# A change to a kernel

A Trainium2 kernel in Tile for eight cores. Each change is traced through the code before it is run; then its result is given, and at the end why.

## The inputs

From the reference program:

~~~python
kernel_name = 'mk_seq_preln_d1_jaxref_r8_60cff7'
_drawn_inputs = setup_float32
def setup_float32(seed: int=0):
    np.random.seed(seed)
    _w = jnp.asarray
    def _L0_attn_setup():
        import jax, jax.numpy as jnp
        import numpy as np
        D_MODEL, D_STATE, BATCH, SEQ_LEN = (128, 64, 4, 512)
        key = jax.random.key(0)
        k1, k2, k3, k4 = jax.random.split(key, 4)
        x = jax.random.normal(k1, (BATCH, SEQ_LEN, D_MODEL), dtype=jnp.float32)
        A = jax.random.normal(k2, (D_STATE, D_STATE), dtype=jnp.float32) * 0.01
        B = jax.random.normal(k3, (D_STATE, D_MODEL), dtype=jnp.float32) * 0.01
        C = jax.random.normal(k4, (D_MODEL, D_STATE), dtype=jnp.float32) * 0.01
        D = jnp.ones((D_MODEL,), dtype=jnp.float32)
        return {'x': x, 'A': A, 'B': B, 'C': C, 'D': D}
    _L0_attn_in = _L0_attn_setup()
    def _L0_ffn_setup():
        import jax, jax.numpy as jnp
        import numpy as np
        B, S, H, F, E = (1, 256, 128, 256, 8)
        def _swiglu(x, wg, wu, wd):
            return jax.nn.silu(x @ wg.T) * (x @ wu.T) @ wd.T
        key = jax.random.key(0)
        ks = jax.random.split(key, 8)
        sc = 1.0 / np.sqrt(H)
        scf = 1.0 / np.sqrt(F)
        return {'hidden_states': jax.random.normal(ks[0], (B, S, H), jnp.float32), 'gate_w': jax.random.normal(ks[1], (E, H), jnp.float32) * sc, 'shared_gate': jax.random.normal(ks[2], (F, H), jnp.float32) * sc, 'shared_up': jax.random.normal(ks[3], (F, H), jnp.float32) * sc, 'shared_down': jax.random.normal(ks[4], (H, F), jnp.float32) * scf, 'r_gate': jax.random.normal(ks[5], (E, F, H), jnp.float32) * sc, 'r_up': jax.random.normal(ks[6], (E, F, H), jnp.float32) * sc, 'r_down': jax.random.normal(ks[7], (E, H, F), jnp.float32) * scf}
    _L0_ffn_in = _L0_ffn_setup()
    _d = {'L0_attn_x': _L0_attn_in['x'], 'L0_attn_A': _L0_attn_in['A'], 'L0_attn_B': _L0_attn_in['B'], 'L0_attn_C': _L0_attn_in['C'], 'L0_attn_D': _L0_attn_in['D'], 'L0_ffn_gate_w': _L0_ffn_in['gate_w'], 'L0_ffn_shared_gate': _L0_ffn_in['shared_gate'], 'L0_ffn_shared_up': _L0_ffn_in['shared_up'], 'L0_ffn_shared_down': _L0_ffn_in['shared_down'], 'L0_ffn_r_gate': _L0_ffn_in['r_gate'], 'L0_ffn_r_up': _L0_ffn_in['r_up'], 'L0_ffn_r_down': _L0_ffn_in['r_down']}
    _x0 = _d['L0_attn_x']
    _d['L0_attn_x'] = jax.random.normal(jax.random.fold_in(jax.random.key(0), 1), (16, 512, 128), dtype=_x0.dtype)
    del _x0
    return _d
def setup_float32(seed=0):
    import zlib
    import numpy as np
    out = dict(_drawn_inputs(seed))
    spreads = {'L0_attn_D': (1.0, 0.2)}
    factors = {'L0_attn_A': 35.827, 'L0_attn_B': 4.788, 'L0_attn_C': 4.686}
    for name, (base, spread) in spreads.items():
        noise = np.random.default_rng([zlib.crc32(name.encode()), seed]).standard_normal(out[name].shape)
        drawn = base * np.exp(spread * noise) if base else spread * noise
        out[name] = jnp.asarray(drawn.astype(out[name].dtype))
    for name, factor in factors.items():
        out[name] = (out[name] * factor).astype(out[name].dtype)
    return out
def setup_inputs():
    return {k: jnp.asarray(v).astype(jnp.bfloat16) for k, v in setup_float32(0).items()}
~~~

## The kernel

This version passes the check below.

~~~python
from concourse import bass, mybir
from concourse.libnrt import (
    PhysicalAddress,
    get_dma_mask_from_physical,
    logical_to_physical_core_id,
)
BF = mybir.dt.bfloat16
F16 = mybir.dt.float16
F32 = mybir.dt.float32
I32 = mybir.dt.int32
AF = mybir.ActivationFunctionType
OP = mybir.AluOpType
AX = mybir.AxisListType
ET = mybir.EngineType
NE = 8
CAP = 64
CORES = 8
SHIFT = 319
BIG = 2048
def input_shard_spec():
    eight = ("core_a", "core_b", "hbm")
    four = ("core_b", "hbm")
    return {"L0_attn_x": (eight, None, None)} | {
        n: (four, None, None) for n in ("L0_ffn_r_gate", "L0_ffn_r_up", "L0_ffn_r_down")}
def phys_of(lg, node):
    return logical_to_physical_core_id(lg % 128, node, trn_type="TRN2")
def die_of(arm):
    rank = arm.logical % CORES
    base = arm.logical - rank
    first = rank - rank % 4
    return rank, base, first, [phys_of(base + first + i, arm.node_id_4) for i in range(4)]
def sent_by(arm):
    return sum(bin(get_dma_mask_from_physical(arm.pa.phys, to)).count("1") for to in die_of(arm)[3])
def kernel(tc, ins, outs):
    nc = tc.nc
    V, S, G, T, Y = nc.vector, nc.scalar, nc.gpsimd, nc.tensor, nc.sync
    x_in = ins["L0_attn_x"]
    out = outs[0]
    with (
        tc.sbuf_pool(name="sb", bufs=1) as sb,
        tc.tile_pool(name="psf", bufs=6, space=bass.MemoryType.PSUM) as psf,
        tc.tile_pool(name="psx", bufs=1, space=bass.MemoryType.PSUM) as psx,
        tc.sbuf_pool(name="rot", bufs=3) as rot,
    ):
        def st(name, shape, dt=BF):
            return sb.tile(shape, dt, name=name, tag=name)
        cnt = [0]
        def ps(dt=F32):
            cnt[0] += 1
            t = psf.tile([128, 512], F32, name=f"ps{cnt[0]}", tag="t")
            return t[:] if dt == F32 else t[:].bitcast(dt)
        x_sb = st("x_sb", [128, 2, 2, 2, 128])
        epst = st("epst", [128, 1], F32)
        G.memset(epst[:], 1e-5)
        warm = st("warm", [128, 1], F32)
        for k, q in ((0, Y), (1, S)):
            q.dma_start(
                out=x_sb[:, k].rearrange("p s j d -> p s (j d)"),
                in_=x_in[:, k * 256:(k + 1) * 256, :].rearrange("s (p j) d -> p s (j d)", j=2),
            )
        S.activation(warm[:], epst[:], AF.Sqrt, bias=epst[:], scale=1.0)
        own = st("own", [128, 2, 3, 256])
        for i, nm in enumerate(("L0_ffn_r_gate", "L0_ffn_r_up")):
            Y.dma_start(out=own[:, :, i], in_=ins[nm][:, :, :].rearrange("e (p j) h -> p e (j h)", j=2))
        Y.dma_start(out=own[:, :, 2], in_=ins["L0_ffn_r_down"][:, :, :].rearrange("e h f -> h e f"))
        Bn = st("Bn", [64, 128])
        Y.dma_start(out=Bn[:], in_=ins["L0_attn_B"][:, :])
        A = ins["L0_attn_A"]
        acol = st("acol", [128, 1])
        Y.dma_start(out=acol[:], in_=bass.AP(getattr(A, "tensor", A), 0, [[0, 2], [65, 64], [1, 1]]))
        Dcol = st("Dcol", [128, 1])
        Y.dma_start(out=Dcol[:], in_=ins["L0_attn_D"][:].rearrange("(p o) -> p o", o=1))
        C = ins["L0_attn_C"]
        Cn = st("Cn", [128, 128])
        Y.dma_start(out=Cn[:].rearrange("p (i c) -> p i c", i=2), in_=bass.AP(getattr(C, "tensor", C), 0, [[64, 128], [0, 2], [1, 64]]))
        gwn = st("gwn", [8, 128])
        Y.dma_start(out=gwn[:], in_=ins["L0_ffn_gate_w"][:, :])
        shr = st("shr", [128, 3, 256])
        for i, nm in enumerate(("L0_ffn_shared_gate", "L0_ffn_shared_up")):
            Y.dma_start(out=shr[:, i], in_=ins[nm][:, :].rearrange("(p j) h -> p (j h)", j=2))
        Y.dma_start(out=shr[:, 2], in_=ins["L0_ffn_shared_down"][:, :])
        mhalf = st("mhalf", [128, 4], F32)
        G.memset(mhalf[:], -0.5)
        ones = st("ones", [128, 128])
        G.memset(ones[:], 1.0)
        onesh = st("onesh", [128, 128], F16)
        G.memset(onesh[:], 1.0)
        CTb = st("CTb", [128, 2, 128])
        identb = st("identb", [128, 128], BF)
        G.affine_select(identb[:], ones[:], [[-1, 128]], OP.is_equal, 0.0, base=0, channel_multiplier=1)
        identh = st("identh", [128, 128], F16)
        G.affine_select(identh[:], onesh[:], [[-1, 128]], OP.is_equal, 0.0, base=0, channel_multiplier=1)
        us = st("us", [128, 128])
        w1 = st("w1", [128, 128])
        eoff = st("eoff", [128, 2, 8])
        ei = st("ei", [128, 2, 8], I32)
        iota = st("iota", [128, 8, CAP], F16)
        iota2 = st("iota2", [128, 8, CAP], F16)
        ioi = st("ioi", [128, 8, CAP], I32)
        npi = st("npi", [128, 1], I32)
        npm = st("npm", [128, 1], F32)
        def consts_late():
            G.memset(CTb[:], 0.0)
            G.affine_select(us[:], ones[:], [[1, 128]], OP.is_gt, 0.0, base=0, channel_multiplier=-1)
            G.affine_select(w1[:], us[:], [[-1, 128]], OP.not_equal, -float(BIG), base=0, channel_multiplier=1)
            G.iota(ei[:], [[0, 2], [256, 8]], base=0, channel_multiplier=0)
            G.tensor_copy(eoff[:], ei[:])
            G.iota(ioi[:], [[256, 8], [1, CAP]], base=-BIG, channel_multiplier=0)
            G.tensor_copy(iota[:], ioi[:])
            G.iota(npi[:], [[0, 1]], base=SHIFT, channel_multiplier=-1)
            G.tensor_copy(npm[:], npi[:])
            G.tensor_scalar(npm[64:128], npm[64:128], float(CAP - 256), None, OP.add)
        class LN:
            def __init__(self, nm, n, src, dst):
                self.n, self.src, self.dst = n, src, dst
                self.stt = st(nm + "st", [128, n, 6], F32)
                self.mv = st(nm + "mv", [128, n, 2], F32)
                self.std = st(nm + "std", [128, n], F32)
                self.rstd = st(nm + "rstd", [128, n], F32)
                self.nb = st(nm + "nb", [128, n], F32)
            def stats(self, *js):
                for j in js:
                    V.bn_stats(self.stt[:, j], self.src(j))
            def aggr(self):
                for j in range(self.n):
                    V.bn_aggr(self.mv[:, j], self.stt[:, j])
            def sqrt(self):
                S.activation(self.std[:], self.mv[:, :, 1], AF.Sqrt, bias=epst[:], scale=1.0)
            def recip(self, nb=True):
                V.reciprocal(self.rstd[:], self.std[:])
                if nb:
                    V.scalar_tensor_tensor(self.nb[:], self.mv[:, :, 0], -1.0, self.rstd[:], OP.mult, OP.mult)
            def rsqrt_pool(self):
                G.tensor_scalar(self.std[:], self.mv[:, :, 1], 1e-5, None, OP.add)
                G.tensor_tensor(self.rstd[:], self.std[:], mhalf[:, 0:self.n], OP.pow)
            def nbias_pool(self):
                G.tensor_tensor(self.nb[:], self.mv[:, :, 0], self.rstd[:], OP.mult)
                G.tensor_scalar(self.nb[:], self.nb[:], -1.0, None, OP.mult)
            def nbias(self):
                V.scalar_tensor_tensor(self.nb[:], self.mv[:, :, 0], -1.0, self.rstd[:], OP.mult, OP.mult)
            def apply(self, j, e):
                if e is S:
                    S.activation(self.dst(j), self.src(j), AF.Identity, bias=self.nb[:, j:j + 1], scale=self.rstd[:, j:j + 1])
                else:
                    e.tensor_scalar(self.dst(j), self.src(j), self.mv[:, j, 0:1], self.rstd[:, j:j + 1], OP.subtract, OP.mult)
        xn = st("xn", [128, 2, 4, 128])
        xnT = st("xnT", [128, 2, 2, 256])
        hT = st("hT", [128, 512])
        smallT = st("smallT", [128, 72])
        diagD = st("diagD", [128, 128])
        BT, gwT = smallT[:, 0:64], smallT[:, 64:72]
        X1 = [psx.tile([128, 512], F32, name=f"X1{s}", tag=f"X1{s}") for s in range(2)]
        x2n = st("x2n", [128, 2, 4, 128])
        x2nT = st("x2nT", [128, 2, 512])
        mine = [st(f"mine{i}", [128, 768]) for i in range(2)]
        Wsh = st("Wsh", [128, 768])
        WG = [st(f"WG{i}", [128, 4, 512]) for i in range(2)]
        WD = [st(f"WD{i}", [128, 4, 256]) for i in range(2)]
        def wgu(e, i, b):
            o = i * 256 + b * 128
            return Wsh[:, o:o + 128] if e == 8 else WG[e % 2][:, e // 2, o:o + 128]
        def wdn(e, b):
            o = b * 128
            return Wsh[:, 512 + o:640 + o] if e == 8 else WD[e % 2][:, e // 2, o:o + 128]
        Dc32 = st("Dc32", [128, 1], F32)
        def x1blk(k, m):
            return X1[k][:, m * 128:(m + 1) * 128]
        stp = {}
        def small_b():
            stp[0] = ps(BF)
            T.transpose(stp[0][:, 0:64], Bn[:], identb[0:64, 0:64])
        def small_b_ev():
            S.copy(BT, stp[0][:, 0:64])
        def small_d():
            G.tensor_copy(Dc32[:], Dcol[:])
            G.tensor_scalar(diagD[:], identb[:], Dc32[:, 0:1], None, OP.mult)
        def small_c():
            stp[1] = ps(BF)
            T.transpose(stp[1][:, 0:128], Cn[:], identb[:])
            T.transpose(stp[1][:, 128:136], gwn[:], identb[0:8, 0:8])
        def small_c_ev():
            S.copy(CTb[0:64, 0], stp[1][0:64, 0:128])
            S.copy(CTb[64:128, 1], stp[1][64:128, 0:128])
            S.copy(gwT, stp[1][:, 128:136])
        def x1_init(k):
            T.matmul(X1[k][:], identb[:], x_sb[:, k].rearrange("p s j d -> p (s j d)"), start=True, stop=False,
                     skip_group_check=True)
        xtp = {}
        def xn_T(k, s):
            tp = xtp[k, s] = ps(BF)
            for j in range(2):
                T.transpose(tp[:, j * 128:(j + 1) * 128], xn[:, k, 2 * s + j], identb[:])
        def xn_ev(k, s, e):
            (S.copy if e is S else V.tensor_copy)(xnT[:, k, s].rearrange("d (p j) -> d j p", j=2),
                                                  xtp[k, s][:, 0:256].rearrange("d (j p) -> d j p", j=2))
        bus = {}
        def bu(k):
            b = bus[k] = ps()
            for s in range(2):
                T.matmul(b[64 * s:64 * s + 64, 0:256], BT, xnT[:, k, s], start=True, stop=True)
        def scan(k, lo=0, hi=256):
            c = k * 256 + lo
            V.tensor_tensor_scan(hT[:, c:k * 256 + hi], acol[:, 0:1].to_broadcast([128, hi - lo]), bus[k][:, lo:hi],
                                 0.0 if c == 0 else hT[:, c - 1:c], OP.mult, OP.add)
        def dmm(k):
            for m in range(4):
                T.matmul(x1blk(k, m), xnT[:, k, m // 2].rearrange("d (p j) -> d j p", j=2)[:, m % 2], diagD[:],
                         start=False, stop=False, skip_group_check=True)
        def cmm(k):
            for j in range(2):
                T.matmul(X1[k][:].rearrange("p (s j d) -> p j s d", s=2, j=2)[:, j],
                         hT[:, k * 256:(k + 1) * 256].rearrange("c (p j) -> c j p", j=2)[:, j],
                         CTb[:], start=False, stop=False, skip_group_check=True)
        hots = st("hots", [128, 4, 2, 8])
        class R:
            def __init__(self, q):
                self.q, self.k, self.s = q, q // 2, q % 2
                self.slh = st(f"slh{q}", [128, 2], F16)
                self.slot = st(f"slot{q}", [128, 2], F32)
                self.sc = st(f"sc{q}", [128, 2], F32)
                self.oh = hots[:, q]
                self.mx = st(f"mx{q}", [128, 2], F32)
                self.th = st(f"th{q}", [128, 2], F32)
                self.srow = st(f"srow{q}", [128, 256], F16)
                self.P = st(f"P{q}", [128, 2, 8 * CAP])
                self.PT = st(f"PT{q}", [128, 4, 256])
        def x2_T(r):
            r.bank = ps()
            for j in range(2):
                T.transpose(r.bank.bitcast(BF)[:, j * 128:(j + 1) * 128], x2n[:, r.k, 2 * r.s + j], identb[:])
        def x2_ev(r, e=S):
            (S.copy if e is S else V.tensor_copy)(x2nT[:, r.k, r.s * 256:(r.s + 1) * 256], r.bank.bitcast(BF)[:, 0:256])
        def logits(r):
            for j in range(2):
                o = r.s * 256 + j * 128
                T.matmul(r.bank[:, 128 + j * 8:136 + j * 8], x2nT[:, r.k, o:o + 128], gwT, start=True, stop=True,
                         skip_group_check=True)
        def top(r):
            V.tensor_reduce(r.mx[:], r.bank[:, 128:144].rearrange("p (j e) -> p j e", j=2), AX.X, OP.max)
        def hot(r):
            V.tensor_tensor(r.oh, r.bank[:, 128:144].rearrange("p (j e) -> p j e", j=2),
                            r.mx[:].unsqueeze(2).to_broadcast([128, 2, 8]), OP.is_equal)
        def score(r):
            S.activation(r.th[:], r.mx[:], AF.Tanh, scale=0.5)
        def cums(r):
            r.cum = r.bank[:, 144:160].rearrange("p (j e) -> p j e", j=2)
            T.matmul(r.cum, identb[:], eoff[:], start=True, stop=False, skip_group_check=True)
            T.matmul(r.cum, w1[:], r.oh, start=False, stop=False, skip_group_check=True)
            T.matmul(r.cum[:, 1], ones[:], r.oh[:, 0], start=False, stop=True, skip_group_check=True)
        def slots(r):
            V.tensor_reduce(r.slot[:], r.cum, AX.X, OP.min)
        def slots_h(r, e):
            e.tensor_copy(r.slh[:], r.slot[:])
        def scores(r, e):
            e.tensor_scalar(r.sc[:], r.th[:], 0.5, 0.5, OP.mult, OP.add)
        full = st("full", [1, 1], I32)
        cnb = {}
        def counts():
            cnb[0] = ps()
            for j in range(2):
                T.matmul(cnb[0][0:1, 0:32], ones[:, 0:1], hots[:, :, j], start=(j == 0), stop=(j == 1), skip_group_check=True)
        def flag():
            V.tensor_reduce(full[:], cnb[0][0:1, 0:32], AX.X, OP.max)
        over = {}
        def load_flag():
            over["n"] = nc.values_load(full[0:1, 0:1], engines=[ET.PE, ET.DVE, ET.Activation, ET.Pool, ET.SP], min_val=0,
                                       max_val=256)
        def mkP(r, j, e=V, dst=None, iota=iota):
            e.tensor_scalar((dst or r.P)[:, j], iota[:].rearrange("p e r -> p (e r)"), r.slot[:, j:j + 1], r.sc[:, j:j + 1],
                            OP.is_equal, OP.mult)
        def srows(r, bank=None):
            r.srp = bank or ps()
            for j in range(2):
                T.matmul(r.srp[:, j * 128:(j + 1) * 128], r.slh[:, j:j + 1].to_broadcast([128, 128]), identh[:],
                         start=True, stop=True)
        def srow_ev(r):
            S.activation(r.srow[:], r.srp[:, 0:256], AF.Identity, bias=npm[:], scale=1.0)
        def mkPT(r, c, e=V, dst=None):
            e.tensor_scalar((dst or r.PT)[:, c], r.srow[:], float(512 * c - BIG + SHIFT), None, OP.is_equal)
        def idle(n):
            tp = ps()
            for _ in range(n):
                T.matmul(tp[:, 0:128], ones[:], ones[:], start=True, stop=True)
        wtp = {}
        def w_T(src, w):
            tp = wtp[w] = ps(BF)
            for i in range(2):
                for j in range(2):
                    o = i * 256 + j * 128
                    T.transpose(tp[:, o:o + 128], src[:, i, j * 128:(j + 1) * 128], identb[:])
            for j in range(2):
                o = 512 + j * 128
                T.transpose(tp[:, o:o + 128], src[:, 2].rearrange("d (q j) -> d j q", j=2)[:, j], identb[:])
        def w_ev(w, dst, lo, hi, e=S):
            (S.copy if e is S else V.tensor_copy)(dst[:, lo:hi], wtp[w][:, lo:hi])
        def share(W, lo, sem):
            for arm in tc.SwitchCoreId([ET.Pool], n=512):
                rank, base, first, peers = die_of(arm)
                for i in range(2):
                    for n in (1, 2, 3, 0):
                        to = peers[(rank + n) % 4]
                        pa = PhysicalAddress.from_phys(to)
                        cc.remote_dma(W[i][:, rank - first], mine[i][:, lo:lo + W[i].shape[2]], remote_sem=cc.sems[sem],
                                      pid=pa.pnc, routing_id=pa.rid, local_sem=cc.sems[6],
                                      dma_engine_mask=get_dma_mask_from_physical(arm.pa.phys, to))
                cc.wait_inc(cc.sems[sem], 2 * sent_by(arm), acquire=[w[:] for w in W])
        recv = [st(f"recv{q}", [128, 8, 256]) for q in range(4)]
        class F:
            o, bank, bank2, bank3, part = "", None, None, None, 4
            def __init__(self, q):
                self.q, self.k, self.s = q, q // 2, q % 2
                self.gu, self.rg, self.ra, self.yps = {}, {}, {}, {}
                self.P, self.PT = r[q].P, r[q].PT
        def gather(f, j):
            if j == 0:
                f.gp = f.bank or ps()
            T.matmul(f.gp, x2n[:, f.k, f.s * 2 + j], f.P[:, j], start=(j == 0), stop=(j == 1))
        def gather_ev(f):
            f.xs = rot.tile([128, 8 * CAP], BF, name=f"xs{f.q}", tag="xs" + f.o, bufs=4)
            S.copy(f.xs[:], f.gp)
        def sh_mm(f):
            f.sp = [ps(), ps()]
            for i in range(2):
                for b in range(2):
                    T.matmul(f.sp[i][:, b * 256:(b + 1) * 256], wgu(8, i, b),
                             x2nT[:, f.k, f.s * 256:(f.s + 1) * 256], start=True, stop=True)
        def sh_silu(f):
            f.sg = rot.tile([128, 512], BF, name=f"sg{f.q}", tag="sg", bufs=2)
            S.activation(f.sg[:], f.sp[0], AF.Silu)
        def sh_mul(f):
            f.sa = rot.tile([128, 512], BF, name=f"sa{f.q}", tag="sa", bufs=2)
            V.tensor_tensor(f.sa[:], f.sg[:], f.sp[1], OP.mult)
        def sh_dn(f):
            for j in range(2):
                for b in range(2):
                    T.matmul(x1blk(f.k, f.s * 2 + j), f.sa[:, b * 256 + j * 128:b * 256 + (j + 1) * 128], wdn(8, b),
                             start=False, stop=False, skip_group_check=True)
        def gu_mm(f, h, i):
            f.gu[h, i] = (f.bank if i == 0 else f.bank3) or ps()
            for e4 in range(4):
                e = 4 * h + e4
                for b in range(2):
                    o = (e4 * 2 + b) * CAP
                    T.matmul(f.gu[h, i][:, o:o + CAP], wgu(e, i, b), f.xs[:, e * CAP:(e + 1) * CAP], start=True, stop=True)
        def silu_table():
            S.activation(warm[:], epst[:], AF.Silu)
        def gu_silu(f, h):
            f.rg[h] = rot.tile([128, 512], BF, name=f"rg{f.q}{h}", tag="rg" + f.o, bufs=16)
            S.activation(f.rg[h][:], f.gu[h, 0], AF.Silu)
        def gu_mul(f, h):
            f.ra[h] = rot.tile([128, 512], BF, name=f"ra{f.q}{h}", tag="ra" + f.o, bufs=16)
            V.tensor_tensor(f.ra[h][:], f.rg[h][:], f.gu[h, 1], OP.mult)
        def dn_mm(f, h):
            if h == 0 or f.part == 2:
                f.yp = f.bank2 or ps()
            for c in (2 * h, 2 * h + 1):
                for b in range(2):
                    for e2 in range(2):
                        o = ((c % 2 * 2 + e2) * 2 + b) * CAP
                        T.matmul(f.yp[64 * e2:64 * e2 + 64, c * 128:(c + 1) * 128], f.ra[h][:, o:o + CAP],
                                 wdn(2 * c + e2, b), start=(b == 0), stop=(b == 1), skip_group_check=True)
            f.yps[2 * h // f.part] = f.yp
        def y_ev(f, h=0):
            if h == 0:
                f.y = rot.tile([128, 512], BF, name=f"y{f.q}", tag="y" + f.o, bufs=4)
            lo, hi = h * f.part * 128, (h + 1) * f.part * 128
            S.copy(f.y[:, lo:hi], f.yps[h][:, lo:hi])
        def ungather(f, h=0):
            for c in range(h * f.part, (h + 1) * f.part):
                for j in range(2):
                    T.matmul(x1blk(f.k, f.s * 2 + j), f.PT[:, c, j * 128:(j + 1) * 128], f.y[:, c * 128:(c + 1) * 128],
                             start=False, stop=(c == 3), skip_group_check=True)
        def fin(f):
            S.copy(recv[f.q][:, 0], X1[f.k][:, f.s * 256:(f.s + 1) * 256])
        def overflow():
            banks = ps(), ps(), ps()
            V.tensor_copy(iota2[:], iota[:])
            with tc.For_i(0, 256 // CAP - 1, 1):
                V.tensor_scalar(iota2[:], iota2[:], float(CAP), None, OP.add)
                for q in range(4):
                    V.tensor_scalar(r[q].srow[:], r[q].srow[:], -float(CAP), None, OP.add)
                    f = F(q)
                    f.o, f.q = "o", f"o{q}"
                    f.bank, f.bank2, f.bank3 = banks
                    f.P = rot.tile([128, 2, 8 * CAP], BF, name=f"Po{q}", tag="Po", bufs=1)
                    f.PT = rot.tile([128, 4, 256], BF, name=f"PTo{q}", tag="PTo", bufs=1)
                    for j in range(2):
                        mkP(r[q], j, V, f.P, iota2)
                    for c in range(4):
                        mkPT(r[q], c, V, f.PT)
                    for j in range(2):
                        gather(f, j)
                    gather_ev(f)
                    for h in range(2):
                        for i in range(2):
                            gu_mm(f, h, i)
                        gu_silu(f, h)
                        gu_mul(f, h)
                        dn_mm(f, h)
                    y_ev(f)
                    ungather(f)
        l1 = [LN(f"l1{k}", 4, lambda m, k=k: x_sb[:, k, m // 2, m % 2], lambda m, k=k: xn[:, k, m]) for k in range(2)]
        l2 = [LN(f"l2{q}", 2, lambda j, q=q: x1blk(q // 2, q % 2 * 2 + j), lambda j, q=q: x2n[:, q // 2, q % 2 * 2 + j])
              for q in range(4)]
        r = [R(q) for q in range(4)]
        f = [F(q) for q in range(4)]
        f[3].part = 2
        with tc.collective(replica_groups=[list(range(8))], shared_outs=[r[:] for r in recv] + [w[:] for w in WG + WD], sems=8) as cc:
            with tc.manual_schedule(engines={ET.PE, ET.DVE, ET.Activation, ET.Pool}):
                idle(12)
                consts_late()
                x1_init(0)
                l1[0].stats(0, 1, 2, 3)
                x1_init(1)
                l1[0].aggr()
                l1[1].stats(0, 1)
                w_T(own[:, 0], 0)
                l1[0].sqrt()
                l1[0].recip(False)
                l1[1].stats(2, 3)
                small_b()
                w_T(own[:, 1], 1)
                l1[0].nbias()
                l1[0].apply(1, V)
                small_b_ev()
                l1[0].apply(3, S)
                l1[0].apply(0, V)
                small_d()
                l1[0].apply(2, V)
                w_ev(0, mine[0], 0, 512, S)
                xn_T(0, 0)
                l1[1].aggr()
                xn_T(0, 1)
                xn_ev(0, 0, V)
                l1[1].sqrt()
                small_c()
                idle(5)
                w_ev(1, mine[1], 512, 768, V)
                xn_ev(0, 1, S)
                small_c_ev()
                l1[1].recip(False)
                w_ev(0, mine[0], 512, 768, V)
                bu(0)
                l1[1].apply(3, G)
                l1[1].nbias()
                dmm(0)
                l1[1].apply(1, V)
                l1[1].apply(0, S)
                scan(0)
                idle(2)
                l1[1].apply(2, S)
                xn_T(1, 0)
                w_ev(1, mine[1], 0, 512, S)
                cmm(0)
                xn_ev(1, 0, V)
                xn_T(1, 1)
                w_T(shr, 2)
                l2[0].stats(0, 1)
                xn_ev(1, 1, S)
                share(WG, 0, 4)
                l2[0].aggr()
                w_ev(2, Wsh, 0, 512, S)
                l2[1].stats(0, 1)
                bu(1)
                share(WD, 512, 5)
                dmm(1)
                l2[1].aggr()
                l2[0].sqrt()
                scan(1, 0, 128)
                idle(11)
                silu_table()
                l2[1].rsqrt_pool()
                l2[0].recip(False)
                scan(1, 128, 256)
                l2[0].apply(1, V)
                cmm(1)
                l2[0].apply(0, V)
                idle(3)
                l2[2].stats(0, 1)
                w_ev(2, Wsh, 512, 768, S)
                l2[1].nbias_pool()
                x2_T(r[0])
                idle(7)
                l2[2].aggr()
                x2_ev(r[0], S)
                l2[1].apply(1, V)
                l2[2].rsqrt_pool()
                l2[3].stats(0, 1)
                logits(r[0])
                l2[1].apply(0, S)
                sh_mm(f[0])
                top(r[0])
                l2[0].nbias()
                hot(r[0])
                score(r[0])
                x2_T(r[1])
                l2[3].aggr()
                cums(r[0])
                scores(r[0], V)
                idle(4)
                x2_ev(r[1], S)
                slots(r[0])
                l2[2].nbias_pool()
                sh_silu(f[0])
                mkP(r[0], 0, V)
                sh_mm(f[1])
                slots_h(r[0], G)
                mkP(r[0], 1, V)
                l2[2].apply(1, S)
                l2[3].rsqrt_pool()
                gather(f[0], 0)
                sh_mul(f[0])
                sh_silu(f[1])
                logits(r[1])
                gather(f[0], 1)
                top(r[1])
                l2[2].apply(0, V)
                gather_ev(f[0])
                srows(r[0])
                sh_dn(f[0])
                hot(r[1])
                sh_mul(f[1])
                l2[3].nbias_pool()
                x2_T(r[2])
                srow_ev(r[0])
                cums(r[1])
                gu_mm(f[0], 1, 0)
                x2_ev(r[2], S)
                l2[3].apply(1, V)
                gu_mm(f[0], 0, 0)
                mkPT(r[0], 2, G)
                score(r[1])
                gu_silu(f[0], 1)
                mkPT(r[0], 0, V)
                logits(r[2])
                scores(r[1], V)
                gu_mm(f[0], 1, 1)
                slots(r[1])
                top(r[2])
                gu_mm(f[0], 0, 1)
                slots_h(r[1], V)
                gu_silu(f[0], 0)
                hot(r[2])
                mkPT(r[0], 3, G)
                gu_mul(f[0], 1)
                srows(r[1])
                cums(r[2])
                l2[3].apply(0, S)
                sh_dn(f[1])
                gu_mul(f[0], 0)
                sh_mm(f[2])
                score(r[2])
                srow_ev(r[1])
                mkPT(r[0], 1, G)
                x2_T(r[3])
                slots(r[2])
                mkPT(r[1], 0, V)
                sh_silu(f[2])
                dn_mm(f[0], 0)
                slots_h(r[2], V)
                scores(r[2], V)
                mkPT(r[1], 2, V)
                mkPT(r[1], 1, G)
                mkP(r[2], 0, V)
                dn_mm(f[0], 1)
                x2_ev(r[3], S)
                mkP(r[2], 1, V)
                srows(r[2])
                y_ev(f[0])
                logits(r[3])
                mkP(r[1], 0, V)
                gather(f[2], 0)
                mkPT(r[1], 3, G)
                gather(f[2], 1)
                top(r[3])
                srow_ev(r[2])
                mkP(r[1], 1, V)
                ungather(f[0])
                score(r[3])
                hot(r[3])
                gather_ev(f[2])
                mkPT(r[2], 2, V)
                mkPT(r[2], 3, V)
                cums(r[3])
                mkPT(r[2], 0, V)
                gather(f[1], 0)
                mkPT(r[2], 1, V)
                fin(f[0])
                sh_mul(f[2])
                gu_mm(f[2], 1, 0)
                gu_mm(f[2], 1, 1)
                gu_silu(f[2], 1)
                scores(r[3], V)
                gather(f[1], 1)
                slots(r[3])
                slots_h(r[3], V)
                sh_dn(f[2])
                mkP(r[3], 1, V)
                gather_ev(f[1])
                gu_mm(f[2], 0, 0)
                gu_mul(f[2], 1)
                gu_mm(f[2], 0, 1)
                gu_silu(f[2], 0)
                counts()
                gu_mm(f[1], 0, 0)
                mkP(r[3], 0, V)
                gu_mm(f[1], 0, 1)
                flag()
                gu_silu(f[1], 0)
                gu_mul(f[2], 0)
                gu_mm(f[1], 1, 0)
                gu_mm(f[1], 1, 1)
                gu_silu(f[1], 1)
                gather(f[3], 0)
                gu_mul(f[1], 0)
                gather(f[3], 1)
                dn_mm(f[2], 0)
                gu_mul(f[1], 1)
                gather_ev(f[3])
                dn_mm(f[2], 1)
                dn_mm(f[1], 0)
                y_ev(f[2])
                dn_mm(f[1], 1)
                gu_mm(f[3], 0, 0)
                y_ev(f[1])
                ungather(f[2])
                gu_silu(f[3], 0)
                gu_mm(f[3], 1, 0)
                fin(f[2])
                gu_mm(f[3], 0, 1)
                gu_silu(f[3], 1)
                ungather(f[1])
                gu_mul(f[3], 0)
                gu_mm(f[3], 1, 1)
                fin(f[1])
                srows(r[3])
                sh_mm(f[3])
                gu_mul(f[3], 1)
                srow_ev(r[3])
                dn_mm(f[3], 0)
                mkPT(r[3], 3, V)
                sh_silu(f[3])
                mkPT(r[3], 1, V)
                dn_mm(f[3], 1)
                mkPT(r[3], 2, V)
                mkPT(r[3], 0, V)
                y_ev(f[3], 0)
                sh_mul(f[3])
                y_ev(f[3], 1)
                ungather(f[3], 0)
                ungather(f[3], 1)
                sh_dn(f[3])
                fin(f[3])
            def deliver():
                for arm in tc.SwitchCoreId([ET.Pool, ET.SP], n=512):
                    rank = arm.logical % CORES
                    base = arm.logical - rank
                    node = arm.node_id_4
                    dst = phys_of(base, node)
                    cc.wait_inc(cc.sems[6], 4 * sent_by(arm), acquire_for_writing=[m[:] for m in mine], block_collective=True)
                    if rank:
                        pa = PhysicalAddress.from_phys(dst)
                        mask = get_dma_mask_from_physical(arm.pa.phys, dst)
                        for q in (0, 2, 1, 3):
                            cc.remote_dma(recv[q][:, rank], recv[q][:, 0], remote_sem=cc.sems[7 if q == 3 and rank > 3 else q],
                                          pid=pa.pnc, routing_id=pa.rid, dma_engine_mask=mask)
                    else:
                        lanes = [0] + [bin(get_dma_mask_from_physical(phys_of(base + c, node), dst)).count("1")
                                       for c in range(1, CORES)]
                        ov = out[:, :, :].rearrange("(r s) (k p j) d -> k s p r (j d)", s=2, k=2, j=2)
                        with tc.manual_schedule(engines={ET.SP}):
                            for q in (0, 2, 1, 3):
                                for lo, hi in [(0, 1), (1, 4), (4, 8)] if q == 3 else [(0, 8)]:
                                    if hi > 1:
                                        far = q == 3 and lo == 4
                                        cc.wait_inc(cc.sems[7 if far else q], sum(lanes[lo:hi]), acquire=[recv[q][:, max(lo, 1):hi]])
                                    Y.dma_start(out=ov[q // 2, q % 2][:, lo:hi], in_=recv[q][:, lo:hi])
            load_flag()
            with tc.If(over["n"] > CAP) as more:
                overflow()
                for q in range(4):
                    S.copy(recv[q][:, 0], X1[q // 2][:, q % 2 * 256:(q % 2 + 1) * 256])
                deliver()
            with more.Else():
                deliver()
~~~

## The check

Each version is built for the chip and then run in the instruction-level simulator with its race detector on. The run must end, and the outputs must be finite and agree with the reference within bounds. A version can fail by a data race, a semaphore race, a deadlock, NaN or inf, wrong values, a read of memory that it has not written, or a refusal by the build. The simulator fills memory that was never written with NaN and refuses most reads of bytes that still belong to an earlier tile. Tile gives a tile its slot at its first write; tiles of one tag take their slots in the order in which the code first writes them, while other ready work may be reordered; a deadlock over slots is found when the kernel is built.

## Change 1, to the kernel above

~~~diff
--- before.py
+++ after.py
@@ -669,8 +669,8 @@
                                        for c in range(1, CORES)]
                         ov = out[:, :, :].rearrange("(r s) (k p j) d -> k s p r (j d)", s=2, k=2, j=2)
                         with tc.manual_schedule(engines={ET.SP}):
-                            for q in (0, 2, 1, 3):
-                                for lo, hi in [(0, 1), (1, 4), (4, 8)] if q == 3 else [(0, 8)]:
+                            for q, cuts in zip((0, 2, 1, 3), ((0, 2, 4, 8), (0, 4, 8), (0, 4, 8), (0, 1, 4, 8))):
+                                for lo, hi in zip(cuts, cuts[1:]):
                                     if hi > 1:
                                         far = q == 3 and lo == 4
                                         cc.wait_inc(cc.sems[7 if far else q], sum(lanes[lo:hi]), acquire=[recv[q][:, max(lo, 1):hi]])
~~~

### Trace

1. The diff has one hunk, in `deliver()`, on the rank 0 arm and the `ET.SP` schedule. The old loop gave q = 0, 2, 1 one piece `(0, 8)` and q = 3 the pieces (0,1), (1,4), (4,8). The new loop gives q = 0 the pieces (0,2), (2,4), (4,8), q = 2 and q = 1 the pieces (0,4), (4,8), and q = 3 the same three as before. It touches the waits on `cc.sems[0]`, `cc.sems[2]`, `cc.sems[1]`, the `acquire` slices of `recv[0..2]`, and the output DMAs. No tile, pool tag, PSUM bank or sender line changes.

2. Pairing and pieces. `zip((0, 2, 1, 3), ...)` pairs q = 0 with (0,2,4,8), 2 with (0,4,8), 1 with (0,4,8), 3 with (0,1,4,8). `zip(cuts, cuts[1:])` then yields adjacent ranges covering 0 to 8 with no overlap. Every output row block is written once, so coverage of `out` is intact.

3. Shapes. `recv[q]` is [128, 8, 256], so `recv[0][:, 0:2]` is [128, 2, 256], and `ov[0, 0][:, 0:2]` has the same p, r, (j d) extents. The outer dimension stays 128 partitions and the last run stays 256 elements. Both sides are SBUF and DRAM on the SP queue with equal dtype. The operands are legal.

4. Acquire slices. For q = 0, `max(lo, 1):hi` gives 1:2, 2:4, 4:8. Together they cover slots 1 to 7, each before the DMA that reads it. Slot 0 is the local `fin(f[0])` or the `S.copy` in the If, which the tile dependency orders. Nothing is left unacquired by name.

5. Totals. `lanes[0]` is 0, so q = 0 waits for lanes[1], then lanes[2]+lanes[3], then lanes[4..7]. If each wait counts on from the last, as `wait_inc` with a per-piece amount implies, the sum is lanes[1..7], the old single amount. q = 2 and q = 1 also sum to lanes[1..7]. No wait asks for more than arrives, so no hang comes from the counts.

6. Who increments `cc.sems[0]`? The sender line is `remote_sem=cc.sems[7 if q == 3 and rank > 3 else q]`. For q = 0 the condition is false for every rank, so ranks 1, 2, 3, 4, 5, 6 and 7 all add to core 0's `cc.sems[0]`. Each adds the number of its DMA lanes.

7. First trip, q = 0, (0, 2). The wait is for `lanes[1]` increments on `cc.sems[0]`, acquiring `recv[0][:, 1:2]`. Does anything make those increments rank 1's? The seven senders run on different cores, each sends once its own `fin(f[0])` data and its wait on `cc.sems[6]` are done, and no line orders rank 1 ahead of rank 5. If rank 5's lanes complete first, the threshold is met while slot 1 is still unwritten or half written. The Trainium skill's DMA page describes the same arithmetic: when several transfers in flight share one semaphore, early completions of one fill the count meant for another. The suspicion stands: this wait can be met by different increments.

8. Middle trip, q = 0, (2, 4). The threshold is lanes[1]+lanes[2]+lanes[3] cumulatively, again out of seven senders. It is ambiguous in the same way. The last trip (4, 8) reaches the full total, which only all seven senders can produce, so that one is sound.

9. q = 2 and q = 1, piece (0, 4). The wait is for lanes[1..3] on `cc.sems[2]` or `cc.sems[1]`, where ranks 4 to 7 also add. Both are ambiguous; their (4, 8) pieces reach the full total.

10. q = 3. Piece (0,1) has no wait, (1,4) waits on `cc.sems[3]`, to which only ranks 1 to 3 send, and (4,8) has `far` true and waits on `cc.sems[7]`, to which only ranks 4 to 7 send. Each wait equals the entire amount sent to its semaphore. This separate semaphore is what makes a partial acquire valid, and `far` remains tied to `q == 3`, so the other quarters get no such separation.

11. Other neighbours. The Pool half of the arm and the `cc.sems[6]` wait are unchanged, and the added `Y.dma_start` calls only read `recv`. No slot pressure or PSUM access is added.

12. Weighing. The first bad wait is q = 0, (0, 2), on `cc.sems[0]`. Its ambiguity is structural on every schedule, since unordered senders share the semaphore. The stale read of slot 1, and wrong or NaN rows from it, are consequences that depend on timing. The detector is expected to object to the wait itself, so the forecast is a semaphore race, with a data race on `recv[0]` as the lesser alternative.

Verdict before the run: it fails with a semaphore race (chance of passing: 4 in 100).

### Result

The version read memory that it had not written, or went out of bounds.

~~~text
concourse.bass_interp.WorkerFailure: Worker process crashed during simulation: 1 (exit code 1)
Worker 1 raised RuntimeError: Attempt to read data for sbuf tensor recv0_170 (id: 48) accessed memory that's partially uninitialized
~~~

## Why change 1 failed

Another version passed the same check. Against the failing version:

~~~diff
--- before.py
+++ after.py
@@ -670,10 +670,11 @@
                         ov = out[:, :, :].rearrange("(r s) (k p j) d -> k s p r (j d)", s=2, k=2, j=2)
                         with tc.manual_schedule(engines={ET.SP}):
                             for q, cuts in zip((0, 2, 1, 3), ((0, 2, 4, 8), (0, 4, 8), (0, 4, 8), (0, 1, 4, 8))):
+                                if q < 3:
+                                    cc.wait_inc(cc.sems[q], sum(lanes), acquire=[recv[q][:, 1:]])
                                 for lo, hi in zip(cuts, cuts[1:]):
-                                    if hi > 1:
-                                        far = q == 3 and lo == 4
-                                        cc.wait_inc(cc.sems[7 if far else q], sum(lanes[lo:hi]), acquire=[recv[q][:, max(lo, 1):hi]])
+                                    if q == 3 and lo:
+                                        cc.wait_inc(cc.sems[7 if lo == 4 else q], sum(lanes[lo:hi]), acquire=[recv[q][:, lo:hi]])
                                     Y.dma_start(out=ov[q // 2, q % 2][:, lo:hi], in_=recv[q][:, lo:hi])
             load_flag()
             with tc.If(over["n"] > CAP) as more:
~~~

Ranks 1 to 7 all raise `cc.sems[q]` for q = 0, 2 and 1: the sender writes `remote_sem=cc.sems[7 if q == 3 and rank > 3 else q]`, and nothing orders the senders. The failing loop divides that one count: `sum(lanes[lo:hi])` with `acquire=[recv[q][:, max(lo, 1):hi]]`. For q = 0 the piece (0, 2) asks for `lanes[1]` only, and (2, 4) for `lanes[2]+lanes[3]` more. Lanes of any other rank can meet those counts. The output DMA then reads a slot of `recv[0]` that its own rank has not filled. The message names `recv0_170`, partially uninitialized, so it is a q = 0 read; the piece is likely (0, 2) or (2, 4), which the message does not say.

The added `cc.wait_inc(cc.sems[q], sum(lanes), acquire=[recv[q][:, 1:]])` under `if q < 3` makes every remote slot wait for all seven senders before the smaller DMAs. That cures the fault. The deciding rule, that a partial count on a shared semaphore does not identify its sender, comes from the code and from the Trainium skill's page "DMA: Bandwidth & Descriptors", which states it for transfers in flight together. A chip would be harmed too: stale or half-landed rows could go to `out`.

The trace in hindsight. Steps 6 to 9 reached the cause. Step 12 went wrong: "The detector is expected to object to the wait itself". It put the stale read below the semaphore race as a timing consequence, without asking which check is met first. `recv` slots 1 to 7 on rank 0 are written only by peers, so an early read meets memory never written, and the check's own text says such memory is filled and such a read fails. The printed code therefore showed both outcomes as live. Whether the read met an unfilled slot depended on arrival order, and only the run settled which failure came first. "On every schedule" is not the mistake: the detector reports a remote increment that the wait did not count and that is ordered neither after the wait nor after the increments it counted, whether it lands before or after the wait. The mistake is that the step did not ask whether the early read would end the run first.

Step 7 called the first threshold met "if rank 5's lanes complete first"; it needs only `lanes[1]` increments from any mix of ranks. The named alternative, a data race on `recv[0]`, is not what the run showed. The faults of step 9 on q = 2 and q = 1 are absent from the passing version, which gives them the same full wait.

To carry over. When a receive wait is cut into pieces, check that each piece's semaphore is raised only by the senders of that piece, or that the wait covers all of them, or that each increment it leaves out is ordered after the wait or after the increments it counts. If the slots have no local writer, weigh a read of unwritten memory as the first symptom beside a semaphore race.
